# A change to a kernel

A Trainium2 kernel in Tile for eight cores. Each change is traced through the code before it is run; then its result is given, and at the end why.

## The inputs

From the reference program:

~~~python
kernel_name = 'mk_adj_resnorm_d2_adj_r2_9432c3'
~~~

The reference program's inputs, by name, type and shape, before any split over the cores:

~~~text
x: bfloat16 [5120, 64]
adj: bfloat16 [5120, 5120]
L0_gnn_W_u: bfloat16 [64, 64]
L0_gnn_diag_u: bfloat16 [2048]
L0_gnn_par_u: bfloat16 [2]
L0_gnn_W_i: bfloat16 [64, 64]
L0_gnn_diag_i: bfloat16 [3072]
L0_gnn_par_i: bfloat16 [2]
L0_gnn_ln_gamma: bfloat16 [64]
L0_gnn_ln_beta: bfloat16 [64]
L1_gnn_W: bfloat16 [64, 64]
L1_gnn_b: bfloat16 [64]
~~~

## The kernel

This version passes the check below. Lines that stand in the diff are not repeated here, as marked.

~~~python
from concourse import bass, mybir
BF = mybir.dt.bfloat16
# ... lines 3 to 8 stand in the diff
EPS = 1e-5
PIECES = ((0, 1), (2, 3), (4,))
G1 = 384
def input_shard_spec():
    return {"x": (SHARD, None), "adj": (None, SHARD)}
def cols(ap, a):
    return ap[:, a:512:4] if a < 4 else ap[:, 512:640]
def kernel(tc, ins, outs):
    nc = tc.nc
    V, S, T, P, Y = nc.vector, nc.scalar, nc.tensor, nc.gpsimd, nc.sync
    out = outs[0]
    adj = ins["adj"]
    with (
        tc.sbuf_pool(name="big", bufs=1) as big,
        tc.sbuf_pool(name="work", bufs=1) as wk,
        tc.psum_pool(name="ps", bufs=1) as ps,
    ):
        A = big.tile([128, 40, 640], BF, name="A")
        AT = big.tile([128, 5, 40, 128], BF, name="AT")
        eall = big.tile([128, 8, 5 * 65], BF, name="eall")
        recv = [big.tile([128, 8, len(pc) * 64], BF, name=f"recv{i}") for i, pc in enumerate(PIECES)]
        zall = [big.tile([128, 8, len(pc) * 64], BF, name=f"zall{i}") for i, pc in enumerate(PIECES)]
# ... lines 31 to 58 stand in the diff
                out=A[:, 5 * g : 5 * g + 4, lo:hi],
# ... lines 60 to 139 stand in the diff
            pt = bank(7, [128, 400], F32, "pt")
# ... lines 141 to 156 stand in the diff
            def pass1(cs, k):
                for a in range(5):
                    for c in cs:
                        T.matmul(
                            pt[:, 65 * c : 65 * c + 65], lhsT=A[:, 5 * k + a, 128 * c : 128 * c + 128],
                            rhs=eall[:, k, 65 * a : 65 * a + 65],
                            start=first[0], stop=(k == 7 and a == 4), skip_group_check=True,
                        )
# ... lines 165 to 230 stand in the diff
            ptv = pt[:, 0:325].rearrange("p (c f) -> p c f", f=65)
            V.tensor_copy(t[:, 0:3, :], ptv[:, 0:3, 0:64])
            ph = [bank(a, [128, 8, 64], F32, f"ph{a}") for a in range(5)]
            opened = set()
            def pass2(a, k, cs, last):
                for c in cs:
                    T.matmul(ph[a][:, k, :], lhsT=AT[:, c, 5 * k + a, :], rhs=t[:, c, :],
                             start=(a not in opened), stop=(last and c == cs[-1]), skip_group_check=True)
# ... lines 239 to 246 stand in the diff
                    pass2(a, k, C1, False)
            pass1(C2, 7)
# ... lines 249 to 255 stand in the diff
                for ai, a in enumerate(pc):
                    for k in range(8):
                        pass2(a, k, C2, True)
                    if a % 2 == 0:
                        S.copy(hs[:, :, ai, :], ph[a][:])
                    else:
                        V.tensor_copy(hs[:, :, ai, :], ph[a][:])
                inc = cc.remote_dma_broadcast_einops(
# ... lines 264 to 278 stand in the diff
            dinv = wk.tile([128, 5], F32, name="dinv")
            V.tensor_scalar(dinv[:], degl[:], 1e-30, None, ALU.max)
# ... lines 281 to 310 stand in the diff
                V.reciprocal(rs1, rs1)
                V.tensor_tensor(m, m, rs1, ALU.mult)
                V.scalar_tensor_tensor(m, sm[:, 3, :], 2.0, m, ALU.mult, ALU.add)
# ... lines 314 to 385 stand in the diff
~~~

## The check

Each version is built for the chip and then run in the instruction-level simulator with its race detector on. The run must end, and the outputs must be finite and agree with the reference within bounds. A version can fail by a data race, a semaphore race, a deadlock, NaN or inf, wrong values, a read of memory that it has not written, or a refusal by the build. The simulator fills memory that was never written with NaN and refuses most reads of bytes that still belong to an earlier tile. Tile gives a tile its slot at its first write; tiles of one tag take their slots in the order in which the code first writes them, while other ready work may be reordered; a deadlock over slots is found when the kernel is built.

## Change 1, to the kernel above

~~~diff
--- before.py
+++ after.py
@@ -3,6 +3,7 @@
 F32 = mybir.dt.float32
 ALU = mybir.AluOpType
 ACTF = mybir.ActivationFunctionType
+ENG = mybir.EngineType
 AX = mybir.AxisListType
 SHARD = ("core_a", "core_b", "hbm")
 GROUPS = [list(range(8))]
@@ -31,28 +32,13 @@
         gath = big.tile([128, 8, 320], BF, name="gath")
         def bank(n, shape, dt, name):
             return ps.tile(shape, dt, name=name, tag=f"b{n}")
-        du, di = ins["L0_gnn_diag_u"], ins["L0_gnn_diag_i"]
-        dTu = wk.tile([4, 640], BF, name="dTu")
-        dTi = wk.tile([5, 640], BF, name="dTi")
-        V.memset(dTu[:, 128:640], 0.0)
-        V.memset(dTi[:, 0:128], 0.0)
         xb = wk.tile([128, 5, 64], BF, name="xb")
-        wst = wk.tile([128, 64], BF, name="wst")
+        d40 = wk.tile([40, 128], BF, name="d40")
+        wui = wk.tile([128, 2, 64], BF, name="wui")
         par = wk.tile([128, 4], BF, name="par")
         gd = wk.tile([128, 2, 128], BF, name="gd")
         bb = wk.tile([128, 64], BF, name="bb")
         w1 = wk.tile([128, 128], BF, name="w1")
-        P.memset(w1[:], 0.0)
-        Y.dma_start(out=xb[:, 0:4, :], in_=ins["x"][0:512, :].rearrange("(p a) f -> p a f", a=4))
-        S.dma_start(out=dTi[1:5, :], in_=di[512:3072].rearrange("(b p) -> b p", p=640))
-        Y.dma_start(out=xb[:, 4, :], in_=ins["x"][512:640, :])
-        S.dma_start(out=dTi[0:1, 128:640], in_=di[0:512].unsqueeze(0))
-        Y.dma_start(out=wst[0:64, :], in_=ins["L0_gnn_W_u"][:, :])
-        S.dma_start(out=dTu[3:4, 0:128], in_=du[1920:2048].unsqueeze(0))
-        S.dma_start(out=dTu[0:3, :], in_=du[0:1920].rearrange("(b p) -> b p", p=640))
-        Y.dma_start(out=wst[64:128, :], in_=ins["L0_gnn_W_i"][:, :])
-        Y.dma_start(out=par[:, 0:2], in_=ins["L0_gnn_par_u"][:].partition_broadcast(128))
-        S.dma_start(out=par[:, 2:4], in_=ins["L0_gnn_par_i"][:].partition_broadcast(128))
         def load(g, lo, hi):
             r0 = 640 * g
             Y.dma_start(
@@ -60,80 +46,102 @@
                 in_=adj[r0 : r0 + 512, lo:hi].rearrange("(p a) c -> p a c", a=4),
             )
             Y.dma_start(out=A[:, 5 * g + 4, lo:hi], in_=adj[r0 + 512 : r0 + 640, lo:hi])
-        for g in range(2):
+        manual = tc.manual_schedule(engines={ENG.PE, ENG.DVE, ENG.Activation, ENG.SP, ENG.Pool})
+        manual.__enter__()
+        Y.dma_start(out=xb[:, 0:4, :], in_=ins["x"][0:512, :].rearrange("(p a) f -> p a f", a=4))
+        S.dma_start(out=d40[0:16, :], in_=ins["L0_gnn_diag_u"][:].rearrange("(r p) -> r p", p=128))
+        Y.dma_start(out=xb[:, 4, :], in_=ins["x"][512:640, :])
+        S.dma_start(out=d40[16:40, :], in_=ins["L0_gnn_diag_i"][:].rearrange("(r p) -> r p", p=128))
+        for g in range(3):
             load(g, 0, G1)
-        S.dma_start(out=w1[0:64, 0:64], in_=ins["L1_gnn_W"][:, :])
-        S.dma_start(out=w1[64:128, 64:128], in_=ins["L1_gnn_W"][:, :])
-        for i, n in enumerate(("L0_gnn_ln_gamma", "L0_gnn_ln_beta")):
-            for r in range(2):
-                S.dma_start(out=gd[:, i, 64 * r : 64 * r + 64], in_=ins[n][:].partition_broadcast(128))
-        S.dma_start(out=bb[:], in_=ins["L1_gnn_b"][:].partition_broadcast(128))
         S.preload_act_table(ACTF.Sqrt)
+        P.memset(w1[:], 0.0)
         idx = wk.tile([128, 136], BF, name="idx")
         P.memset(idx[:], 1.0)
         P.affine_select(idx[:], idx[:], pattern=[[1, 136]], base=-8, channel_multiplier=-1,
                         compare_op=ALU.is_equal, fill=0.0)
         ident = idx[:, 8:136]
-        sel = wk.tile([128, 896], F32, name="sel")
+        for r in range(2):
+            P.dma_start(out=wui[64 * r : 64 * r + 64, 0, :], in_=ins["L0_gnn_W_u"][:, :])
+            P.dma_start(out=wui[64 * r : 64 * r + 64, 1, :], in_=ins["L0_gnn_W_i"][:, :])
+        P.dma_start(out=par[:, 0:2], in_=ins["L0_gnn_par_u"][:].partition_broadcast(128))
+        P.dma_start(out=par[:, 2:4], in_=ins["L0_gnn_par_i"][:].partition_broadcast(128))
+        idd = wk.tile([40, 2, 40], BF, name="idd")
+        P.memset(idd[:], 0.0)
+        P.tensor_copy(idd[0:16, 0, :], ident[0:16, 0:40])
+        P.tensor_tensor(idd[:, 1, :], ident[0:40, 0:40], idd[:, 0, :], ALU.subtract)
+        for r in range(2):
+            P.dma_start(out=w1[64 * r : 64 * r + 64, 64 * r : 64 * r + 64], in_=ins["L1_gnn_W"][:, :])
+        for i, n in enumerate(("L0_gnn_ln_gamma", "L0_gnn_ln_beta")):
+            P.dma_start(out=gd[:, i, 0:64], in_=ins[n][:].partition_broadcast(128))
+        P.dma_start(out=bb[:], in_=ins["L1_gnn_b"][:].partition_broadcast(128))
+        epsc = wk.tile([128, 1], F32, name="epsc")
+        P.memset(epsc[:], EPS)
         cb = wk.tile([128, 128], BF, name="cb")
-        om = wk.tile([128, 2], F32, name="om")
+        om = wk.tile([128, 2], BF, name="om")
         P.memset(cb[:], 0.0)
         P.memset(cb[0:64, 0:64], -1.0 / 64)
         P.memset(cb[64:128, 64:128], -1.0 / 64)
+        P.tensor_tensor(cb[:], cb[:], ident, ALU.add)
         P.memset(om[:], 0.0)
         P.memset(om[0:64, 0:1], 1.0)
         P.memset(om[64:128, 1:2], 1.0)
-        P.tensor_tensor(cb[:], cb[:], ident, ALU.add)
-        epsc = wk.tile([128, 1], F32, name="epsc")
-        P.memset(epsc[:], EPS)
         vpid = nc.vector.partition_id()
+        np_ = len(PIECES)
         with tc.collective(
             replica_groups=GROUPS,
             shared_outs=[eall[:], *[r[:] for r in recv], *[z[:] for z in zall], gath[:]],
-            sems=2 + 2 * len(PIECES),
+            sems=3 + 2 * np_,
         ) as cc:
-            np_ = len(PIECES)
-            sem_e, sem_g, sem_h, sem_z = cc.sems[0], cc.sems[1], cc.sems[2 : 2 + np_], cc.sems[2 + np_ : 2 + 2 * np_]
+            sem_e, sem_g, sem_h, sem_z = cc.sems[0], cc.sems[1:3], cc.sems[3 : 3 + np_], cc.sems[3 + np_ : 3 + 2 * np_]
             xm = wk.tile([128, 5], F32, name="xm")
             V.tensor_reduce(xm[:], xb[:], AX.X, ALU.add)
-            wsum = wk.tile([128, 1], F32, name="wsum")
-            V.tensor_reduce(wsum[:], wst[:], AX.X, ALU.add)
             V.tensor_scalar(xm[:], xm[:], 1.0 / 64, None, ALU.mult)
+            xc = wk.tile([128, 5, 64], F32, name="xc")
+            V.tensor_tensor(xc[:], xb[:], xm[:].unsqueeze(2).to_broadcast([128, 5, 64]), ALU.subtract)
+            eown = wk.tile([128, 5, 65], BF, name="eown")
+            V.memset(eown[:, :, 64:65], 1.0)
+            pxx = bank(2, [128, 3, 128], BF, "pxx")
+            for q in range(3):
+                n = 128 if q < 2 else 64
+                T.transpose(pxx[0:n, q, :], xb[:].rearrange("p a f -> p (a f)")[:, 128 * q : 128 * q + n], ident)
+            xt = wk.tile([128, 3, 128], BF, name="xt")
+            V.tensor_copy(xt[:, 0:2, :], pxx[:, 0:2, :])
+            V.tensor_copy(xt[0:64, 2, :], pxx[0:64, 2, :])
+            wsum = wk.tile([128, 2], F32, name="wsum")
+            V.tensor_reduce(wsum[:], wui[:], AX.X, ALU.add)
             V.tensor_scalar(wsum[:], wsum[:], 1.0 / 64, None, ALU.mult)
+            wc = wk.tile([128, 2, 64], BF, name="wc")
+            V.tensor_tensor(wc[:], wui[:], wsum[:].unsqueeze(2).to_broadcast([128, 2, 64]), ALU.subtract)
+            pd = bank(0, [128, 5, 2, 8], F32, "pd")
+            for a in range(4):
+                for r in range(4):
+                    T.matmul(pd[32 * r : 32 * r + 32, a, :, :], lhsT=d40[:, a::4], rhs=idd[:, :, r:40:5],
+                             start=True, stop=True, tile_position=(0, 32 * r), skip_group_check=True)
+            T.matmul(pd[:, 4, :, :], lhsT=d40[:], rhs=idd[:, :, 4:40:5], start=True, stop=True, skip_group_check=True)
+            py0 = bank(1, [128, 3, 128], F32, "py0")
+            py1 = bank(3, [128, 2, 128], F32, "py1")
+            yw = [(py0, py1)[a % 2][:, a // 2, :] for a in range(5)]
+            for a in range(5):
+                r = 64 * (a % 2)
+                T.matmul(yw[a], lhsT=xt[r : r + 64, a // 2, :], rhs=wc[r : r + 64, :, :].rearrange("p i f -> p (i f)"),
+                         start=True, stop=True, skip_group_check=True)
             pp = wk.tile([128, 2], F32, name="pp")
             V.tensor_tensor(pp[:], par[:, 0:4:2], par[:, 1:4:2], ALU.mult)
-            wc = wk.tile([128, 64], BF, name="wc")
-            V.tensor_scalar(wc[:], wst[:], wsum[:, 0:1], None, ALU.subtract)
-            pd = bank(0, [128, 2, 5, 8], F32, "pd")
-            for a in range(5):
-                T.matmul(pd[:, 0, a, :], lhsT=cols(dTu[:], a), rhs=ident[0:4, 0:8], start=True, stop=True)
-                T.matmul(pd[:, 1, a, :], lhsT=cols(dTi[:], a), rhs=idx[0:5, 5:13], start=True, stop=True)
             dloc = wk.tile([128, 2, 5], F32, name="dloc")
             for i in range(2):
-                V.tensor_scalar(dloc[:, i, :].unsqueeze(2), pd[:, i, :, bass.ds(vpid, 1)], pp[:, i : i + 1], None, ALU.mult)
-            xd = wk.tile([128, 5, 2, 64], BF, name="xd")
-            V.tensor_tensor(xd[:, :, 0, :], xb[:], dloc[:, 0, :].unsqueeze(2).to_broadcast([128, 5, 64]), ALU.mult)
-            V.tensor_tensor(xd[:, :, 1, :], xb[:], dloc[:, 1, :].unsqueeze(2).to_broadcast([128, 5, 64]), ALU.mult)
-            pxt = bank(1, [128, 5, 128], BF, "pxt")
+                V.tensor_scalar(dloc[:, i, :].unsqueeze(2), pd[:, :, i, bass.ds(vpid, 1)], pp[:, i : i + 1], None, ALU.mult)
             for a in range(5):
-                T.transpose(pxt[:, a, :], xd[:, a, :, :].rearrange("p i f -> p (i f)"), ident)
-            xc = wk.tile([128, 5, 64], F32, name="xc")
-            V.tensor_tensor(xc[:], xb[:], xm[:].unsqueeze(2).to_broadcast([128, 5, 64]), ALU.subtract)
-            xdt = wk.tile([128, 5, 128], BF, name="xdt")
-            V.tensor_copy(xdt[:], pxt[:])
-            pe = bank(0, [128, 5, 64], F32, "pe")
+                V.scalar_tensor_tensor(xc[:, a, :], yw[a][:, 0:64], dloc[:, 0, a : a + 1], xc[:, a, :], ALU.mult, ALU.add)
             for a in range(5):
-                T.matmul(pe[:, a, :], lhsT=xdt[:, a, :], rhs=wc[:], start=True, stop=True)
-            eown = wk.tile([128, 5, 65], BF, name="eown")
-            V.memset(eown[:, :, 64:65], 1.0)
-            V.tensor_tensor(eown[:, :, 0:64], pe[:], xc[:], ALU.add)
+                V.scalar_tensor_tensor(eown[:, a, 0:64], yw[a][:, 64:128], dloc[:, 1, a : a + 1], xc[:, a, :], ALU.mult, ALU.add)
             inc = cc.remote_dma_broadcast_einops(
                 eall[:], eown[:].rearrange("p a f -> p (a f)"), remote_sem=sem_e, repeat="R p f -> S p R f"
             )
             cc.wait_inc(sem_e, inc, acquire=[eall[:]])
             gate = wk.tile([1, 64], BF, name="gate")
-            Y.dma_start(out=gate[:], in_=eown[0:1, 0, 0:64])
-            for g in range(2, 8):
+            Y.dma_start(out=gate[:], in_=eown[0:1, 4, 0:64])
+            for g in range(3, 8):
                 load(g, 0, G1)
             for g in range(8):
                 load(g, G1, 640)
@@ -141,16 +149,16 @@
             evac = [0]
             def copy_out(dst, src):
                 evac[0] += 1
-                if evac[0] % 5 in (1, 3):
+                if evac[0] % 2:
+                    V.tensor_copy(dst, src)
+                else:
                     S.copy(dst, src)
-                else:
-                    V.tensor_copy(dst, src)
             rot = [0]
             def transposes(cs, js, banks):
                 tp = bank(banks[rot[0] % len(banks)], [128, len(cs), len(js), 128], BF, "tp")
                 rot[0] += 1
-                for ci, c in enumerate(cs):
-                    for ji, j in enumerate(js):
+                for ji, j in enumerate(js):
+                    for ci, c in enumerate(cs):
                         T.transpose(tp[:, ci, ji, :], A[:, j, 128 * c : 128 * c + 128], ident)
                 copy_out(AT[:, cs[0] : cs[-1] + 1, js[0] : js[-1] + 1, :], tp[:])
             first = [True]
@@ -165,66 +173,62 @@
                         first[0] = False
             C1, C2 = [0, 1, 2], [3, 4]
             LAG = 3
-            allb = [0, 1, 2, 3, 4, 5, 6]
-            def trans1(k):
+            allb = [4, 5, 6, 2, 0, 1, 3]
+            def params():
+                P.tensor_copy(gd[:, :, 64:128], gd[:, :, 0:64])
+                pg = bank(0, [128, 2, 128], BF, "pg")
+                for i in range(2):
+                    T.transpose(pg[:, i, :], gd[:, i, :], ident)
+                gcol = wk.tile([128, 1], F32, name="gcol")
+                V.tensor_copy(gcol[:], pg[:, 0, 0:1])
+                bth = wk.tile([128, 128], BF, name="bth")
+                V.tensor_scalar(bth[:], pg[:, 1, :], 0.5, None, ALU.mult)
+                cb2 = wk.tile([128, 128], BF, name="cb2")
+                P.tensor_scalar(cb2[:], cb[:], 2.0, None, ALU.mult)
+                pcw = bank(1, [128, 128], F32, "pcw")
+                T.matmul(pcw[:], lhsT=cb[:], rhs=w1[:], start=True, stop=True)
+                cw2 = wk.tile([128, 128], BF, name="cw2")
+                V.tensor_scalar(cw2[:], pcw[:], 2.0, None, ALU.mult)
+                r1 = wk.tile([128, 2, 65], BF, name="r1")
+                V.tensor_scalar(r1[:, :, 0:64], pcw[:].rearrange("p (a f) -> p a f", a=2), gcol[:, 0:1], None, ALU.mult)
+                P.tensor_scalar(r1[:, :, 64:65], om[:].unsqueeze(2), gcol[:, 0:1], None, ALU.mult)
+                r2 = wk.tile([128, 2, 2], BF, name="r2")
+                P.tensor_copy(r2[:, :, 0:1], om[:].unsqueeze(2))
+                P.tensor_scalar(r2[:, :, 1:2], om[:].unsqueeze(2), gcol[:, 0:1], gcol[:, 0:1], ALU.mult, ALU.mult)
+                pX = bank(2, [128, 320], F32, "pX")
+                pxc = bank(0, [128, 320], F32, "pxc")
+                pgx = bank(3, [128, 3, 128], F32, "pgx")
+                for q in range(3):
+                    n = 128 if q < 2 else 64
+                    for dst, rhs in ((pX, cw2), (pxc, cb2)):
+                        T.matmul(dst[:, 128 * q : 128 * q + n], lhsT=xt[0:n, q, :], rhs=rhs[0:n, 0:n], start=True, stop=False)
+                        T.matmul(dst[:, 128 * q : 128 * q + n], lhsT=bth[0:n, :], rhs=rhs[0:n, 0:n], start=False, stop=True)
+                    T.matmul(pgx[0:n, q, :], lhsT=cb2[0:n, 0:n], rhs=xt[0:n, q, :], start=True, stop=False)
+                    T.matmul(pgx[0:n, q, :], lhsT=cb2[0:n, 0:n], rhs=bth[0:n, :], start=False, stop=True)
+                X = wk.tile([128, 5, 64], F32, name="X")
+                S.copy(X[:].rearrange("p a f -> p (a f)"), pX[:])
+                x2c = wk.tile([128, 5, 64], F32, name="x2c")
+                S.copy(x2c[:].rearrange("p a f -> p (a f)"), pxc[:])
+                sqx = wk.tile([128, 5, 64], F32, name="sqx")
+                P.tensor_tensor(sqx[:], x2c[:], x2c[:], ALU.mult)
+                gxt = wk.tile([128, 3, 128], F32, name="gxt")
+                V.tensor_scalar(gxt[:, 0:2, :], pgx[:, 0:2, :], gcol[:, 0:1], None, ALU.mult)
+                V.tensor_scalar(gxt[0:64, 2, :], pgx[0:64, 2, :], gcol[0:64, 0:1], None, ALU.mult)
+                s5 = wk.tile([128, 5], F32, name="s5")
+                V.tensor_reduce(s5[:], sqx[:], AX.X, ALU.add)
+                sel = wk.tile([128, 896], BF, name="sel")
+                P.memset(sel[:], 1.0)
+                P.affine_select(sel[:], sel[:], pattern=[[1, 896]], base=-384, channel_multiplier=-1,
+                                compare_op=ALU.is_equal, fill=0.0)
+                return r1, r2, X, x2c, gxt, s5, sel
+            for k in range(8):
                 transposes(C1, [5 * k, 5 * k + 1], allb)
                 transposes(C1, [5 * k + 2, 5 * k + 3], allb)
                 transposes(C1, [5 * k + 4], allb)
-            for k in range(8):
-                trans1(k)
+                if k == 2:
+                    r1, r2, X, x2c, gxt, s5, sel = params()
                 if k >= LAG:
                     pass1(C1, k - LAG)
-                if k == 4:
-                    pg = bank(0, [128, 2, 128], BF, "pg")
-                    for i in range(2):
-                        T.transpose(pg[:, i, :], gd[:, i, :], ident)
-                    gcol = wk.tile([128, 1], F32, name="gcol")
-                    V.tensor_copy(gcol[:], pg[:, 0, 0:1])
-                    bth = wk.tile([128, 128], BF, name="bth")
-                    V.tensor_scalar(bth[:], pg[:, 1, :], 0.5, None, ALU.mult)
-                    pcw = bank(1, [128, 128], F32, "pcw")
-                    T.matmul(pcw[:], lhsT=cb[:], rhs=w1[:], start=True, stop=True)
-                    cw2 = wk.tile([128, 128], BF, name="cw2")
-                    V.tensor_scalar(cw2[:], pcw[:], 2.0, None, ALU.mult)
-                    r1 = wk.tile([128, 2, 65], BF, name="r1")
-                    V.tensor_scalar(r1[:, :, 0:64], pcw[:].rearrange("p (a f) -> p a f", a=2), gcol[:, 0:1], None, ALU.mult)
-                    P.tensor_scalar(r1[:, :, 64:65], om[:].unsqueeze(2), gcol[:, 0:1], None, ALU.mult)
-                    r2 = wk.tile([128, 2, 2], BF, name="r2")
-                    P.tensor_copy(r2[:, :, 0:1], om[:].unsqueeze(2))
-                    P.tensor_scalar(r2[:, :, 1:2], om[:].unsqueeze(2), gcol[:, 0:1], gcol[:, 0:1], ALU.mult, ALU.mult)
-                    cb2 = wk.tile([128, 128], BF, name="cb2")
-                    P.tensor_scalar(cb2[:], cb[:], 2.0, None, ALU.mult)
-                    pxx = bank(2, [128, 3, 128], BF, "pxx")
-                    for q in range(3):
-                        n = 128 if q < 2 else 64
-                        T.transpose(pxx[0:n, q, :], xb[:].rearrange("p a f -> p (a f)")[:, 128 * q : 128 * q + n], ident)
-                    xt = wk.tile([128, 3, 128], BF, name="xt")
-                    V.tensor_copy(xt[:, 0:2, :], pxx[:, 0:2, :])
-                    V.tensor_copy(xt[0:64, 2, :], pxx[0:64, 2, :])
-                    pX = bank(3, [128, 320], F32, "pX")
-                    pxc = bank(4, [128, 320], F32, "pxc")
-                    pgx = bank(5, [128, 3, 128], F32, "pgx")
-                    for q in range(3):
-                        n = 128 if q < 2 else 64
-                        for dst, rhs in ((pX, cw2), (pxc, cb2)):
-                            T.matmul(dst[:, 128 * q : 128 * q + n], lhsT=xt[0:n, q, :], rhs=rhs[0:n, 0:n], start=True, stop=False)
-                            T.matmul(dst[:, 128 * q : 128 * q + n], lhsT=bth[0:n, :], rhs=rhs[0:n, 0:n], start=False, stop=True)
-                        T.matmul(pgx[0:n, q, :], lhsT=cb2[0:n, 0:n], rhs=xt[0:n, q, :], start=True, stop=False)
-                        T.matmul(pgx[0:n, q, :], lhsT=cb2[0:n, 0:n], rhs=bth[0:n, :], start=False, stop=True)
-                    X = wk.tile([128, 5, 64], F32, name="X")
-                    S.copy(X[:].rearrange("p a f -> p (a f)"), pX[:])
-                    x2c = wk.tile([128, 5, 64], F32, name="x2c")
-                    V.tensor_copy(x2c[:].rearrange("p a f -> p (a f)"), pxc[:])
-                    sqx = wk.tile([128, 5, 64], F32, name="sqx")
-                    P.tensor_tensor(sqx[:], x2c[:], x2c[:], ALU.mult)
-                    s5 = wk.tile([128, 5], F32, name="s5")
-                    V.tensor_reduce(s5[:], sqx[:], AX.X, ALU.add)
-                    gxt = wk.tile([128, 3, 128], F32, name="gxt")
-                    V.tensor_scalar(gxt[:, 0:2, :], pgx[:, 0:2, :], gcol[:, 0:1], None, ALU.mult)
-                    V.tensor_scalar(gxt[0:64, 2, :], pgx[0:64, 2, :], gcol[0:64, 0:1], None, ALU.mult)
-                    P.memset(sel[:], 1.0)
-                    P.affine_select(sel[:], sel[:], pattern=[[1, 896]], base=-384, channel_multiplier=-1,
-                                    compare_op=ALU.is_equal, fill=0.0)
             for k in range(8 - LAG, 8):
                 pass1(C1, k)
             t = wk.tile([128, 5, 64], BF, name="t")
@@ -239,8 +243,8 @@
                     opened.add(a)
             rot[0] = 0
             for k in range(8):
-                transposes(C2, [5 * k, 5 * k + 1, 5 * k + 2, 5 * k + 3], [5, 6])
-                transposes(C2, [5 * k + 4], [5, 6])
+                transposes(C2, [5 * k, 5 * k + 1, 5 * k + 2], [5, 6])
+                transposes(C2, [5 * k + 3, 5 * k + 4], [5, 6])
                 if k >= 1:
                     pass1(C2, k - 1)
                 for a in range(5):
@@ -249,7 +253,7 @@
             V.tensor_copy(t[:, 3:5, :], ptv[:, 3:5, 0:64])
             deg = wk.tile([128, 5], F32, name="deg")
             V.tensor_scalar(deg[:].unsqueeze(2), ptv[:, :, 64:65], 1.0, None, ALU.add)
-            hss = []
+            dsp = wk.tile([128, 5, 2], BF, name="dsp")
             for i, pc in enumerate(PIECES):
                 nb = len(pc)
                 hs = wk.tile([128, 8, nb, 64], BF, name=f"hs{i}")
@@ -264,15 +268,16 @@
                     recv[i][:], hs[:].rearrange("p k a f -> p k (a f)"), remote_sem=sem_h[i], rearrange="R p S f -> S p R f"
                 )
                 cc.wait_inc(sem_h[i], inc, acquire=[recv[i][:]])
-                hss.append(hs)
-            pdg = bank(5, [128, 4], F32, "pdg")
+            V.tensor_copy(dsp[:, :, 0], deg[:])
+            V.tensor_tensor(dsp[:, :, 1], deg[:], dsp[:, :, 0], ALU.subtract)
+            pdg = bank(5, [128, 4, 2], F32, "pdg")
             for a in range(4):
                 for c in range(4):
                     o = 384 - 128 * c + a
-                    T.matmul(pdg[:, a : a + 1], lhsT=sel[:, o : o + 509 : 4], rhs=deg[:, c : c + 1],
+                    T.matmul(pdg[:, a, :], lhsT=sel[:, o : o + 509 : 4], rhs=dsp[:, c, :],
                              start=(c == 0), stop=(c == 3), skip_group_check=True)
             degl = wk.tile([128, 5], F32, name="degl")
-            V.tensor_copy(degl[:, 0:4], pdg[:])
+            V.tensor_reduce(degl[:, 0:4], pdg[:], AX.X, ALU.add)
             V.tensor_copy(degl[:, 4:5], deg[:, 4:5])
             pos = wk.tile([128, 5], F32, name="pos")
             V.tensor_scalar(pos[:], degl[:], 0.0, None, ALU.is_gt)
@@ -281,30 +286,32 @@
             S.activation(dinv[:], dinv[:], ACTF.Sqrt)
             V.reciprocal(dinv[:], dinv[:])
             V.tensor_tensor(dinv[:], dinv[:], pos[:], ALU.mult)
-            zs, sts = [], []
-            for i, pc in enumerate(PIECES):
-                nb = len(pc)
-                n = 64 * nb
-                a0 = pc[0]
-                q = a0 // 2
+            L = [dict() for _ in PIECES]
+            def ln_a(i):
+                d, pc = L[i], PIECES[i]
+                n, q = 64 * len(pc), pc[0] // 2
                 pht = bank((6, 5, 6)[i], [128, 128], F32, "pht")
                 for s in range(8):
                     T.matmul(pht[0:n, :], lhsT=recv[i][:, s, :], rhs=ident, start=(s == 0), stop=(s == 7))
-                sq = wk.tile([128, 128], BF, name=f"sq{i}")
-                S.activation(sq[0:n, :], pht[0:n, :], ACTF.Square)
-                htb = wk.tile([128, 128], BF, name=f"htb{i}")
-                V.tensor_copy(htb[0:n, :], pht[0:n, :])
-                hx = wk.tile([128, 128], F32, name=f"hx{i}")
-                V.tensor_tensor(hx[0:n, :], pht[0:n, :], gxt[0:n, q, :], ALU.mult)
+                d["sq"] = wk.tile([128, 128], BF, name=f"sq{i}")
+                d["htb"] = wk.tile([128, 128], BF, name=f"htb{i}")
+                d["hx"] = wk.tile([128, 128], BF, name=f"hx{i}")
+                S.activation(d["sq"][0:n, :], pht[0:n, :], ACTF.Square)
+                V.tensor_copy(d["htb"][0:n, :], pht[0:n, :])
+                V.tensor_tensor(d["hx"][0:n, :], pht[0:n, :], gxt[0:n, q, :], ALU.mult)
+            def ln_b(i):
+                d, pc = L[i], PIECES[i]
+                nb = len(pc)
+                n, a0 = 64 * nb, pc[0]
                 pst = bank((0, 1, 2)[i], [128, 2, 68], F32, "pst")
-                T.matmul(pst[:, 0:nb, 65:67], lhsT=sq[0:n, :], rhs=r2[0:n, 0:nb, :], start=True, stop=True, skip_group_check=True)
-                T.matmul(pst[:, 0:nb, 0:65], lhsT=htb[0:n, :], rhs=r1[0:n, 0:nb, :], start=False, stop=True, skip_group_check=True)
-                T.matmul(pst[:, 0:nb, 67:68], lhsT=hx[0:n, :], rhs=om[0:n, 0:nb].unsqueeze(2), start=False, stop=True, skip_group_check=True)
-                st = wk.tile([128, 6, nb], F32, name=f"st{i}")
-                rs1, rs2, m, nm = st[:, 0, :], st[:, 1, :], st[:, 2, :], st[:, 3, :]
+                T.matmul(pst[:, 0:nb, 65:67], lhsT=d["sq"][0:n, :], rhs=r2[0:n, 0:nb, :], start=True, stop=True, skip_group_check=True)
+                T.matmul(pst[:, 0:nb, 0:65], lhsT=d["htb"][0:n, :], rhs=r1[0:n, 0:nb, :], start=False, stop=True, skip_group_check=True)
+                T.matmul(pst[:, 0:nb, 67:68], lhsT=d["hx"][0:n, :], rhs=om[0:n, 0:nb].unsqueeze(2), start=False, stop=True, skip_group_check=True)
+                st = d["st"] = wk.tile([128, 6, nb], F32, name=f"st{i}")
+                rs1, rs2, m = st[:, 0, :], st[:, 1, :], st[:, 2, :]
                 sv = pst[:, 0:nb, 64:68].rearrange("p a s -> p s a")
                 S.activation(rs1, sv[:, 1, :], ACTF.Sqrt, bias=epsc[:, 0:1], scale=1.0 / 64)
-                sm = wk.tile([128, 4, nb], F32, name=f"sm{i}")
+                sm = d["sm"] = wk.tile([128, 4, nb], F32, name=f"sm{i}")
                 V.tensor_copy(sm[:], sv)
                 V.scalar_tensor_tensor(m, sm[:, 0, :], -1.0 / 64, sm[:, 0, :], ALU.mult, ALU.mult)
                 V.tensor_tensor(m, m, sm[:, 2, :], ALU.add)
@@ -314,72 +321,104 @@
                 V.tensor_tensor(m, m, rs1, ALU.mult)
                 V.tensor_tensor(m, m, s5[:, a0 : a0 + nb], ALU.add)
                 S.activation(rs2, m, ACTF.Sqrt, bias=epsc[:, 0:1], scale=1.0 / 64)
-                yv = wk.tile([128, nb, 64], F32, name=f"yv{i}")
+                yv = d["yv"] = wk.tile([128, nb, 64], F32, name=f"yv{i}")
                 for ai in range(nb):
                     V.scalar_tensor_tensor(yv[:, ai, :], pst[:, ai, 0:64], st[:, 0, ai : ai + 1], X[:, a0 + ai, :],
                                            ALU.mult, ALU.add)
+            def ln_c(i):
+                d, pc = L[i], PIECES[i]
+                nb, a0 = len(pc), pc[0]
+                st = d["st"]
+                rs2, m = st[:, 1, :], st[:, 2, :]
                 V.reciprocal(rs2, rs2)
                 V.tensor_tensor(m, rs2, dinv[:, a0 : a0 + nb], ALU.mult)
-                z = wk.tile([128, nb, 64], BF, name=f"z{i}")
-                V.tensor_tensor(z[:], yv[:], m.unsqueeze(2).to_broadcast([128, nb, 64]), ALU.mult)
+                z = d["z"] = wk.tile([128, nb, 64], BF, name=f"z{i}")
+                V.tensor_tensor(z[:], d["yv"][:], m.unsqueeze(2).to_broadcast([128, nb, 64]), ALU.mult)
                 inc = cc.remote_dma_broadcast_einops(
                     zall[i][:], z[:].rearrange("p a f -> p (a f)"), remote_sem=sem_z[i], repeat="R p f -> S p R f"
                 )
                 cc.wait_inc(sem_z[i], inc, acquire=[zall[i][:]])
-                zs.append(z)
-                sts.append((st, sm))
-            x1s = []
-            for i, pc in enumerate(PIECES):
-                nb = len(pc)
-                a0 = pc[0]
-                st, sm = sts[i]
-                rs1, rs2, nm = st[:, 0, :], st[:, 1, :], st[:, 3, :]
-                phr = bank((5, 6, 7)[i], [128, nb, 64], F32, "phr")
+            def hrow(i):
+                nb = len(PIECES[i])
+                phr = L[i]["phr"] = bank((5, 6, 7)[i], [128, nb, 64], F32, "phr")
                 for s in range(8):
                     T.matmul(phr[:], lhsT=ident, rhs=recv[i][:, s, :].rearrange("p (a f) -> p a f", f=64),
                              start=(s == 0), stop=(s == 7))
-                V.scalar_tensor_tensor(nm, sm[:, 0, :], -1.0 / 64, rs1, ALU.mult, ALU.mult)
+            def resid(i):
+                d, pc = L[i], PIECES[i]
+                nb, a0 = len(pc), pc[0]
+                st, sm = d["st"], d["sm"]
+                V.scalar_tensor_tensor(st[:, 3, :], sm[:, 0, :], -1.0 / 64, st[:, 0, :], ALU.mult, ALU.mult)
                 hg = wk.tile([128, nb, 64], F32, name=f"hg{i}")
-                V.tensor_tensor(hg[:], phr[:], gd[:, 0:1, 0:64].to_broadcast([128, nb, 64]), ALU.mult)
-                x1 = wk.tile([128, nb, 64], F32, name=f"x1{i}")
+                V.tensor_tensor(hg[:], d["phr"][:], gd[:, 0:1, 0:64].to_broadcast([128, nb, 64]), ALU.mult)
+                x1 = d["x1"] = wk.tile([128, nb, 64], F32, name=f"x1{i}")
                 for ai in range(nb):
                     V.scalar_tensor_tensor(hg[:, ai, :], hg[:, ai, :], st[:, 0, ai : ai + 1], x2c[:, a0 + ai, :],
                                            ALU.mult, ALU.add)
                     V.tensor_scalar(x1[:, ai, :], hg[:, ai, :], st[:, 3, ai : ai + 1], st[:, 1, ai : ai + 1], ALU.add, ALU.mult)
-                x1s.append(x1)
+            ln_a(0)
+            ln_b(0)
+            ln_a(1)
+            ln_c(0)
+            ln_b(1)
+            ln_a(2)
+            ln_c(1)
+            ln_b(2)
+            ln_c(2)
+            hrow(0)
+            hrow(1)
             py = [bank((3, 4, 0, 1, 2)[c], [128, 64], F32, f"py{c}") for c in range(5)]
-            for i, pc in enumerate(PIECES):
-                for ai, a in enumerate(pc):
-                    T.matmul(py[a][:], lhsT=ident, rhs=zs[i][:, ai, :], start=True, stop=False, skip_group_check=True)
-            for i, pc in enumerate(PIECES):
-                last = i == len(PIECES) - 1
-                rows = [(k, ai, a) for k in range(8) for ai, a in enumerate(pc)]
-                order = [(r, c) for c in range(5) for r in rows] if last else [(r, c) for r in rows for c in range(5)]
-                for (k, ai, a), c in order:
-                    T.matmul(
-                        py[c][:], lhsT=cols(A[:, 5 * k + a, :], c), rhs=zall[i][:, k, 64 * ai : 64 * ai + 64],
-                        start=False, stop=(last and (k, ai, a) == rows[-1]), skip_group_check=True,
-                    )
+            def own(i):
+                for ai, a in enumerate(PIECES[i]):
+                    T.matmul(py[a][:], lhsT=ident, rhs=L[i]["z"][:, ai, :], start=True, stop=False, skip_group_check=True)
+            def pass3(i, c, k, last):
+                for ai, a in enumerate(PIECES[i]):
+                    T.matmul(py[c][:], lhsT=cols(A[:, 5 * k + a, :], c), rhs=zall[i][:, k, 64 * ai : 64 * ai + 64],
+                             start=False, stop=(last and ai == len(PIECES[i]) - 1), skip_group_check=True)
+            for i in range(np_):
+                own(i)
+            hrow(2)
+            for i in range(np_):
+                resid(i)
+            for k in range(8):
+                for c in range(5):
+                    pass3(0, c, k, False)
             fin = wk.tile([128, 5, 64], BF, name="fin")
             fs = wk.tile([128, 4, 5], F32, name="fs")
-            for i, pc in enumerate(PIECES):
-                for ai, a in enumerate(pc):
-                    u = wk.tile([128, 64], F32, name=f"u{a}")
-                    V.scalar_tensor_tensor(u[:], py[a][:], dinv[:, a : a + 1], bb[:], ALU.mult, ALU.add)
-                    V.scalar_tensor_tensor(u[:], u[:], 0.0, x1s[i][:, ai, :], ALU.max, ALU.add, accum_out=fs[:, 0, a : a + 1])
-                    V.tensor_scalar(fs[:, 1, a : a + 1], fs[:, 0, a : a + 1], -1.0 / 64, None, ALU.mult)
-                    w = wk.tile([128, 64], F32, name=f"w{a}")
-                    S.activation(w[:], u[:], ACTF.Square, bias=fs[:, 1, a : a + 1], accum_out=fs[:, 2, a : a + 1])
-                    S.activation(fs[:, 3, a : a + 1], fs[:, 2, a : a + 1], ACTF.Sqrt, bias=epsc[:, 0:1], scale=1.0 / 64)
-                    V.reciprocal(fs[:, 3, a : a + 1], fs[:, 3, a : a + 1])
-                    V.tensor_scalar(fin[:, a, :], u[:], fs[:, 1, a : a + 1], fs[:, 3, a : a + 1], ALU.add, ALU.mult)
-            inc = cc.remote_dma_broadcast_einops(
-                gath[:], fin[:].rearrange("p a f -> p (a f)"), remote_sem=sem_g, repeat="R p f -> S p R f"
-            )
-            cc.wait_inc(sem_g, inc, acquire=[gath[:]])
+            us = {}
+            def fin_a(a):
+                i = next(i for i, pc in enumerate(PIECES) if a in pc)
+                u = us[a] = wk.tile([128, 64], F32, name=f"u{a}")
+                V.scalar_tensor_tensor(u[:], py[a][:], dinv[:, a : a + 1], bb[:], ALU.mult, ALU.add)
+                V.scalar_tensor_tensor(u[:], u[:], 0.0, L[i]["x1"][:, a - PIECES[i][0], :], ALU.max, ALU.add,
+                                       accum_out=fs[:, 0, a : a + 1])
+                V.tensor_scalar(fs[:, 1, a : a + 1], fs[:, 0, a : a + 1], -1.0 / 64, None, ALU.mult)
+                w = wk.tile([128, 64], F32, name=f"w{a}")
+                S.activation(w[:], u[:], ACTF.Square, bias=fs[:, 1, a : a + 1], accum_out=fs[:, 2, a : a + 1])
+                S.activation(fs[:, 3, a : a + 1], fs[:, 2, a : a + 1], ACTF.Sqrt, bias=epsc[:, 0:1], scale=1.0 / 64)
+            def fin_b(a):
+                V.reciprocal(fs[:, 3, a : a + 1], fs[:, 3, a : a + 1])
+                V.tensor_scalar(fin[:, a, :], us[a][:], fs[:, 1, a : a + 1], fs[:, 3, a : a + 1], ALU.add, ALU.mult)
+            def gather(lo, hi, sem):
+                inc = cc.remote_dma_broadcast_einops(
+                    gath[:, :, 64 * lo : 64 * hi], fin[:, lo:hi, :].rearrange("p a f -> p (a f)"),
+                    remote_sem=sem, repeat="R p f -> S p R f",
+                )
+                cc.wait_inc(sem, inc, acquire=[gath[:]])
+            for c in range(5):
+                for i in range(1, np_):
+                    for k in range(8):
+                        pass3(i, c, k, i == np_ - 1 and k == 7)
+                fin_a(c)
+                if c >= 1:
+                    fin_b(c - 1)
+            fin_b(4)
+            gather(0, 3, sem_g[0])
+            gather(3, 5, sem_g[1])
         ov = out[:, :].rearrange("(k n) f -> k n f", k=8)
         Y.dma_start(
             out=ov[:, 0:512, :].rearrange("k (p a) f -> p k (a f)", a=4),
             in_=gath[:, :, 0:256],
         )
         S.dma_start(out=ov[:, 512:640, :].rearrange("k p f -> p k f"), in_=gath[:, :, 256:320])
+        manual.__exit__(None, None, None)
~~~

### Trace

1. Hunks in order.
 - `ENG` is added for `manual_schedule`.
 - Diagonal tiles `dTu`, `dTi` and `wst` go; `d40` [40,128] and `wui` [128,2,64] come. Parameter loads move to the Pool queue.
 - Manual order on PE, DVE, Activation, SP and Pool, entered before the first load and left at the end.
 - `idd` masks are added; `om` becomes BF; `sel` moves and becomes BF.
 - Semaphores go from 2+2·3 to 3+2·3, with two for the gather.
 - The embedding is rebuilt: `pxx` bank 2, `pd` bank 0, `py0` bank 1, `py1` bank 3.
 - Loads 0..2 precede the gate; bank rotation becomes `[4, 5, 6, 2, 0, 1, 3]`; `params()` runs at k == 2.
 - C2 transposes are grouped 3+2; the degree is split into `dsp`; `pdg` is [128,4,2].
 - The layer norm, pass 3 and the finish become functions; the gather is split 3+2.

2. Does `d40` hold what `pd` needs? `diag_u` has 2048 values (16 rows) and `diag_i` 3072 (24 rows), so rows 0..39 are all written. Core k owns rows 5k..5k+4. For a<4 the node at partition p is 4p+a. With p = 32r+j it is 128r+4j+a, which is row 5k+r, column 4j+a. `lhsT=d40[:, a::4]` gives 32 columns; `rhs=idd[:, :, r:40:5]` gives [40,2,8], picking row 5k+r. r=0 picks 0,5..35; r=3 picks 3,8..38; chunk 4 picks 4,9..39. The indices agree.

3. Does `idd` separate the two kinds? It is zeroed, `idd[0:16, 0, :]` takes the identity, and `idd[:, 1, :]` is identity minus that, so rows 16..39 fall to i=1. Each Pool core reads only its own partitions, and the tracked dependencies order the rest.

4. Are the tiled `pd` writes legal? Output 32r:32r+32 matches `tile_position=(0, 32 * r)`, the rows start at 0, and M=32. Four column tiles write four quadrants of bank 0. The Trainium skill's PSUM page says a `first_mm` clears bits over bank × written quadrants, not data, so later starts leave the finished a-slots intact. Column tiles may share a bank on disjoint partitions; the page's hazard is different row tiles, and all of these start at row 0. K=40 spans two row strips; the Trainium skill does not say that this is refused.

5. Row tiles in the `yw` products: odd a uses rows 64..127, even a rows 0..63. Do they share a bank? `(py0, py1)[a % 2]` sends a=0,2,4 to bank 1 and a=1,3 to bank 3, so row tiles 0 and 64 never meet in one bank. `wc[64:128]` holds a copy because `wui` is loaded for r=0 and r=1. For a=4, `xt[0:64, 2, :]` is read, which is exactly what was copied.

6. Algebra: before, (x·d) times centred W; now d times (x·Wc), added into `xc`, first u then i. `xm` is scaled before `xc` is formed. `dloc` reads `pd[:, :, i, bass.ds(vpid, 1)]`, [128,5,1]. Each `scalar_tensor_tensor` has one PSUM tensor, one fp32 [128,1] scalar and one SBUF tensor, which is legal for the Vector engine. The value is the same up to rounding.

7. Manual order and slots: could an in-order queue wait on something behind itself? Rotation is k=0: 4,5,6; k=1: 2,0,1; k=2: 3,4,5. Bank 2 at k=1 follows the `pxx` copies; bank 0 follows the `dloc` reads; banks 1 and 3 follow the `eown` adds. `params()` takes 0,1,2, then 0 again for `pxc` after `gcol` and `bth` read `pg`, then 3. At k=3 the banks are 6,2,0, after both `S.copy` calls; k=4 takes 1,3,4, after `cw2`, `r1` and `gxt`. Every releasing read precedes the next write in program order, so no cycle arises here.

8. Later banks: `pdg` 5, then `pht` 6,5,6. `ln_a(1)` follows `degl`; `ln_a(2)` follows `ln_a(0)`'s three reads. `pst` takes 0,1,2 after the `hs` copies. `phr` takes 5,6,7, with bank 7 after the last `ptv` read. `py[2..4]` take 0,1,2 after the `yv` reads in `ln_b`. All are earlier in the code.

9. `om` in BF: its first matmul partner `hx` is BF too, so dtypes agree; 1.0 and 0.0 are exact. `hx` is rounded, a small relative error in one cross term of a variance. `dsp` holds the rounded degree and its remainder, and `V.tensor_reduce(degl[:, 0:4], pdg[:], AX.X, ALU.add)` adds them in fp32. Each `pdg` group runs c=0..3 before the next a starts, so no open group loses its bits. `sel` is written in `params()`, before this use.

10. `gd` columns 64..127 are now filled by the Pool copy in `params()`; the DMAs into 0..63 and the transposes after are tracked. `w1` is memset before its two DMAs. `gxt[64:128, 2]` is never written; `ln_a(2)` has n=64 and reads only 0:64.

11. Transposes in C2: [128,2,3,128] BF is 1536 bytes, within a bank; the blocks 5k..5k+2 and 5k+3..5k+4 cover all five.

12. Layer norm order: `ln_a(0) ln_b(0) ln_a(1) ln_c(0) ...`. `ln_c` inverts `rs2` before `resid` reads `st[:, 1, :]`; `dinv` is complete earlier. Each `z` exists before `own`. Each `py[c]` starts in `own`, then gets piece 0 for all k, then pieces 1 and 2. The stop is at i=2, k=7; `fin_a(c)` follows. While DVE reads `py[c]`, PE writes `py[c+1]` in another bank.

13. Cross-core waits: every core issues broadcasts and waits in one order, and each wait follows its own broadcast. A wait therefore needs only peers' earlier broadcasts, and no loop between cores appears. The engines that carry these waits are not shown.

14. Semaphores: `sem_e` 0, `sem_g` 1:3, `sem_h` 3:6, `sem_z` 6:9; nine in all, each with one broadcast per core. No wait shares increments.

15. Split gather: columns 0:192, then 192:320. Does the output read columns 192:256 too early? The SP DMA reads 0:256, spanning both parts. Both `cc.wait_inc(sem, inc, acquire=[gath[:]])` name the whole tile, so the reads follow the second wait as well as the first. A peer's second part may arrive before this core passes the first wait, but nothing reads `gath` between the waits. Whether the builder objects to acquiring one tile twice is not printed.

16. Early loads: `load(0..2)` target A blocks no one touched. The gate reads `eown[0:1, 4, 0:64]`, written by the last add. SP stalls there, and PE work before `eown` needs no load behind the gate.

17. Weighing: no fault was followed to a failure. The riskiest new access is the split gather into `gath`, closed by both acquires covering `gath[:]`. Next is the K=40 tiled matmul, whose start partitions match its position. The forecast is a pass, with residual doubt about the builder's view of those two.

Verdict before the run: it passes the check (chance of passing: 75 in 100).

### Result

The version passed the check.

## Why change 1 passed

A near version failed with a data race:

~~~text
concourse.bass_interp.WorkerRaceCondition: Worker process crashed during simulation: 1 (exit code 1), 2 (exit code 1), 3 (exit code 1), 4 (exit code 1), 5 (exit code 1), 6 (exit code 1), 7 (exit code 1), 8 (exit code 1)
[cut]
~~~

From that version to this one:

~~~diff
--- before.py
+++ after.py
@@ -122,5 +122,5 @@
             py0 = bank(1, [128, 3, 128], F32, "py0")
             py1 = bank(3, [128, 2, 128], F32, "py1")
-            yw = [py0[:, 0, :], py0[:, 1, :], py0[:, 2, :], py1[:, 0, :], py1[:, 1, :]]
+            yw = [(py0, py1)[a % 2][:, a // 2, :] for a in range(5)]
             for a in range(5):
                 r = 64 * (a % 2)
~~~

The easiest place to break is the five `yw` products. `r = 64 * (a % 2)` puts even `a` on rows 0 to 63 of the array and odd `a` on rows 64 to 127. Both are K=64 row tiles, and each writes all four quadrants of its output bank.

The deciding rule is the PSUM page of the Trainium skill: different row tiles may not access one PSUM bank at the same time, and software must prevent it. The TensorE page shows matmuls on distinct row groups running concurrently, so issue order alone does not separate them.

In the near version, `py0` (bank 1) took `a` = 0, 1, 2 from rows 0, 64, 0, and `py1` (bank 3) took `a` = 3, 4 from rows 64, 0. The near version failed with `WorkerRaceCondition` in workers 1 to 8. The printed text names no pair; `a` = 0 and 1, `a` = 1 and 2, and `a` = 3 and 4 each put two row tiles into one bank.

The differing line is `yw = [(py0, py1)[a % 2][:, a // 2, :] for a in range(5)]`. It sends rows 0 to bank 1 (`a` = 0, 2, 4) and rows 64 to bank 3 (`a` = 1, 3), so no bank sees two row tiles. The change replaces single full-height embedding matmuls with these half-height ones. A chip run is not run.

The trace in hindsight. The forecast was right. Step 5 decided it: it recounted the banks by parity and closed the hazard that broke the near version.

Step 13 is false in "The engines that carry these waits are not shown": `cc.wait_inc` by default executes nothing and itself holds no engine; later accesses to the acquired buffers wait. Step 15 also words the call as a wait, in "before this core passes the first wait": the call itself holds no engine; later accesses to `gath` wait. Its conclusion stands, since both calls acquire `gath[:]`.

The result settles, for build and simulator, the doubts about acquiring `gath` twice and about K=40 tiled matmuls. Step 15's doubt rested on unseen builder behaviour.

To carry over. When a change splits matmuls between operand partitions 0 and 64, tabulate the row tile, PSUM bank and quadrants of each output and check that no bank × quadrant receives two row tiles that can run together.
